# A change to a kernel

A Trainium2 kernel in raw Bass. Each change is traced through the code before it is run; then its result is given, and at the end why.

## The inputs

From the reference program:

~~~python
kernel_name = 'mk_xattn_ffn_d4_seqx_r8_530e8c'
~~~

The reference program's inputs, by name, type and shape:

~~~text
x: float32 [4, 256, 256]
itok_BxS_13_99985: int32 [4, 256]
ctx_2048: float32 [4, 256, 256]
L0_ffn_w1: float32 [682, 256]
L0_ffn_w3: float32 [682, 256]
L0_ffn_w2: float32 [256, 682]
L1_xattn_w: float32 [256]
L1_xattn_u: float32 [256]
L1_ffn_gate_weight: float32 [64, 256]
L1_ffn_inv_mapping: int32 [8, 8]
L1_ffn_mask_up_W: float32 [8, 256, 8]
L1_ffn_gate_W: float32 [8, 176, 256]
L1_ffn_gate_qa: float32 [8, 8, 8, 256]
L1_ffn_gate_qb: float32 [8, 8, 176, 8]
L1_ffn_gate_scale: float32 [8, 176]
L1_ffn_up_W: float32 [8, 176, 256]
L1_ffn_up_qa: float32 [8, 8, 8, 256]
L1_ffn_up_qb: float32 [8, 8, 176, 8]
L1_ffn_up_scale: float32 [8, 176]
L1_ffn_down_W: float32 [8, 256, 176]
L1_ffn_down_qa: float32 [8, 8, 8, 176]
L1_ffn_down_qb: float32 [8, 8, 256, 8]
L1_ffn_down_scale: float32 [8, 256]
L1_ffn_sh_gate_W: float32 [352, 256]
L1_ffn_sh_up_W: float32 [352, 256]
L1_ffn_sh_down_W: float32 [256, 352]
L2_xattn_Wq: float32 [256, 256]
L2_xattn_bq: float32 [256]
L2_xattn_Wkv: float32 [256, 512]
L2_xattn_bkv: float32 [512]
L2_xattn_Wp: float32 [256, 256]
L2_xattn_bp: float32 [256]
L2_ffn_w1: float32 [704, 256]
L2_ffn_w2: float32 [704, 256]
L2_ffn_w3: float32 [256, 704]
L3_xattn_Wq: float32 [256, 256]
L3_xattn_Wg: float32 [256, 256]
L3_xattn_bg: float32 [256]
L3_xattn_Wkv: float32 [512, 256]
L3_xattn_Wo: float32 [256, 256]
L3_ffn_gate_w: float32 [1024, 256]
L3_ffn_up_w: float32 [1024, 256]
L3_ffn_down_w: float32 [256, 1024]
~~~

## The kernel

This version passes the check below. Parts that the changes do not touch are left out, as marked.

~~~python
from contextlib import ExitStack
import math
import concourse.bass as bass
from concourse import mybir
ALU = mybir.AluOpType
ACT = mybir.ActivationFunctionType
AX = mybir.AxisListType
F32 = mybir.dt.float32
BF16 = mybir.dt.bfloat16
I32 = mybir.dt.int32
I16 = mybir.dt.int16
F32R = mybir.dt.float32r
P = 128
D = 256
KC = D // P
BATCH = 4
SEQ = 256
TOK = BATCH * SEQ
TT = TOK // P
HALF = 512
# ... lines 21 to 32 left out
HEADS = 16
HD = D // HEADS
# ... lines 35 to 43 left out
def build(nc, a, out, stop=None):
# ... lines 45 to 48 left out
    with ExitStack() as ctx:
        def sb(name, shape, dt=F32):
            return ctx.enter_context(nc.sbuf_tensor(name, shape, dt))
        def sem(name):
            return ctx.enter_context(nc.semaphore(name))
        ps = ctx.enter_context(nc.psum_tensor("ps", [P, 8, 512], F32))
# ... lines 55 to 57 left out
        sq = sb("sq", [P, KC, HALF])
# ... lines 59 to 65 left out
        ident_b = sb("ident_b", [P, P], BF16)
# ... lines 67 to 168 left out
        rt = dict(mx=c([TT]), sum=c([TT]), e=c([TT, NE]), sc=c([TT, NE + 2]), top=c([TT, 8]),
                  mr=c([TT, NE + 2]), wd=c([TT, NE]), wdT=c([TOK]), fl=c([TT, NE]), fm=c([TT, NE]),
                  gmx=c([TT * NF]), gt=c([TT, GATES]))
        moe = dict(xe=xc[:, 0], s=xc[:, 1], h=sq[:, 0, :], pack=sq[:, 1, :], wr=act_buf[:, :, :], sr=hid_buf[:, :, :],
# ... lines 173 to 176 left out
        q3 = c([TT, HEADS, 3, HD], BF16)
        k3 = c([TT, HEADS, 3, HD], BF16)
        k_end = c.at / 256
        q_s = c([HEADS, TOK], BF16)
        k_s = c([HEADS, TOK], BF16)
        v_tok = c([TT, D], BF16)
        q_tok = c([TT, D])
        k_tok = c([TT, D])
# ... lines 185 to 191 stand in the diff
        wq2 = c2([KC, D])
        bq_row = c2([D], parts=1)
        bk_row = c2([D], parts=1)
        wp2 = hid_buf[:, 1, :].rearrange("p (k n) -> p k n", k=KC)
        assert c.at / 256 <= late_at
# ... lines 197 to 202 stand in the diff
        wt_l2 = [c([KC, H2], F32R), c([KC, H2], F32R), c([6, D], F32R)]
        lx_nat = [c([KC, D]), c([KC, D]), c([KC, D]), c([4, D])]
        lx_t = [c([KC, D]), c([KC, D]), c([KC, D]), c([KC, 2 * D])]
        c3 = Cut(c.at / 256)
        xn_parts["l2"] = [c3([KC, TOK], F32R) for _ in range(2)]
        hid_parts["l2"] = c3([3, 2, HALF], F32R)
        assert c3.at / 256 <= late_at
        kf = c([TT, D])
# ... lines 211 to 233 left out
        dve_step, act_step, pool_step = sem("dve_step"), sem("act_step"), sem("pool_step")
        const_ready = sem("const_ready")
        load = {n: sem("load_" + n) for n in ("ctx", "x", "tid", "l0", "l1", "mu", "wku", "inv", "moe0", "moe1",
                                               "l2w", "l2x", "l2", "l3x", "bg", "l3")}
        turned, evac_act, evac_dve = sem("turned"), sem("evac_act"), sem("evac_dve")
        weights_fixed = sem("weights_fixed")
        x_ready = sem("x_ready")
        ln_mean, ln_xc, ln_sq, ln_var, ln_sd, ln_diag, ln_rows, xn_ready = (sem(n) for n in (
            "ln_mean", "ln_xc", "ln_sq", "ln_var", "ln_sd", "ln_diag", "ln_rows", "xn_ready"))
        hid_ready, act_ready, gated, hid_used, y_ready = (sem(n) for n in (
            "hid_ready", "act_ready", "gated", "hid_used", "y_ready"))
        xn_high, xn_low, hid_high, hid_low = (sem(n) for n in ("xn_high", "xn_low", "hid_high", "hid_low"))
        tern_part, tern_sum = sem("tern_part"), sem("tern_sum")
        mx_step = sem("mx_step")
        exp_in, exp_out = sem("exp_in"), sem("exp_out")
        wk_o, wk_e2, wk_p, wk_num = (sem(n) for n in ("wk_o", "wk_e2", "wk_p", "wk_num"))
        rt_logits, rt_wd, rt_wdt, rt_wdt_sb, rt_flat, rt_gt, rt_gatest, rt_gates_sb = (sem(n) for n in (
            "rt_logits", "rt_wd", "rt_wdt", "rt_wdt_sb", "rt_flat", "rt_gt", "rt_gatest", "rt_gates_sb"))
        moe_masked, moe_fixed, moe_turn_a, moe_turn_d, moe_ev_act, moe_ev_dve, slots_clear = (sem(n) for n in (
            "moe_masked", "moe_fixed", "moe_turn_a", "moe_turn_d", "moe_ev_act", "moe_ev_dve", "slots_clear"))
        moe_xh, moe_xl, moe_high = sem("moe_xh"), sem("moe_xl"), sem("moe_high")
        (moe_mu, moe_wrm, moe_srm, moe_xe, moe_wr, moe_sr, moe_a, moe_aw, moe_h, moe_s, moe_sm, moe_hg, moe_ad,
         moe_awd, moe_y, moe_x) = (sem(n) for n in (
             "moe_mu", "moe_wrm", "moe_srm", "moe_xe", "moe_wr", "moe_sr", "moe_a", "moe_aw", "moe_h", "moe_s",
             "moe_sm", "moe_hg", "moe_ad", "moe_awd", "moe_y", "moe_x"))
# ... lines 259 to 267 stand in the diff
            "lx_kv", "lx_min_r", "lx_exp_r", "lx_kf", "lx_v", "lx_sum", "lx_bd"))
        lx_qg, lx_qmin_r, lx_act, lx_qf, lx_att, lx_or, lx_x = (sem(n) for n in (
            "lx_qg", "lx_qmin_r", "lx_act", "lx_qf", "lx_att", "lx_or", "lx_x"))
        xt_turned, xt_copied, xq_ready, xq_turned, xq_copied = (sem(n) for n in (
            "xt_turned", "xt_copied", "xq_ready", "xq_turned", "xq_copied"))
        res_copied = sem("res_copied")
        m_gu, m_act, m_mul, m_h, m_ht, m_htc, m_o, m_res = (sem(n) for n in (
            "m_gu", "m_act", "m_mul", "m_h", "m_ht", "m_htc", "m_o", "m_res"))
        stored = [sem("stored_even"), sem("stored_odd")]
        groups = []
        def turn_in(rows, nat, dst, wait, fixed):
# ... lines 279 to 285 left out
            for r0, ws in todo:
                turns = [(P, w, k * 256 + j * P, nat[0:w, r0 // P + j, k * P:(k + 1) * P])
                         for k in range(KC) for j, w in enumerate(ws)]
                n = sum(ws)
# ... lines 290 to 335 left out
        def copied(g):
            n = sum(d == by_dve[g] for d in by_dve[0:g + 1])
# ... lines 338 to 359 left out
        def copy_out(eng, name, dve, part=None):
            for g in part_of(name, part):
# ... lines 362 to 364 left out
                for dst, m, col, step, n in groups[g][1]:
# ... lines 366 to 369 left out
                    else:
                        last = eng.activation(dst, src, ACT.Copy)
# ... lines 372 to 396 left out
        def ln_steps(n):
            if n < 6:
                return dict(mean=0, xc=0, sq=1, var=1, sd=2, diag=2, rows=2, xn=2, parts=2)
            if n == 6:
                return dict(mean=1, xc=1, sq=2, var=2, sd=3, diag=3, rows=4, xn=5, parts=5)
            return dict(mean=1, xc=1, sq=2, var=3, sd=4, diag=4, rows=5, xn=6, parts=7)
        def head_by_dve(n):
# ... lines 404 to 416 stand in the diff
            sp.dma_start(x_nat, a["x"].rearrange("b (c p) d -> p (b c) d", p=P)).then_inc(load["x"], 16)
            sp.dma_start(ctx_nat, a["ctx_2048"].rearrange("b (c p) d -> p (b c) d", p=P)).then_inc(load["ctx"], 16)
            sp.dma_start(tid, a["itok_BxS_13_99985"].rearrange("b s -> (b s)").partition_broadcast(P)
                         ).then_inc(load["tid"], 16)
            def rows_in(dst, src, s):
                full = src.shape[0] // P
                sp.dma_start(dst[:, 0:full, :], src[0:full * P, :].rearrange("(c p) d -> p c d", p=P)).then_inc(s, 16)
                if src.shape[0] % P:
                    sp.dma_start(dst[0:src.shape[0] % P, full, :], src[full * P:, :]).then_inc(s, 16)
# ... lines 426 to 429 left out
            sp.dma_start(gw_nat[0:NE, :], a["L1_ffn_gate_weight"]).then_inc(load["mu"], 16)
            for k in range(KC):
                sp.dma_start(mu_nat[:, k], a["L1_ffn_mask_up_W"][:, k * P:(k + 1) * P, :].rearrange("f p k -> p f k")
                             ).then_inc(load["mu"], 16)
            sp.dma_start(inv_row[0:NE], a["L1_ffn_inv_mapping"].rearrange("f k -> (f k)").partition_broadcast(NE)
# ... lines 435 to 439 left out
            def load_slot(f, s):
                b = slots[s]
                done = load[f"moe{s}"]
                f1 = bass.ds(f, 1)
                def go(dst, src, columns=False):
                    sp.dma_start(dst, src, allow_slow_non_contiguous=columns).then_inc(done, 16)
# ... lines 446 to 468 left out
            sp.wait_ge(x_ready, 2 * LN["wkv"] + 2)
            for n, d in (("L1_xattn_w", wk["w"]), ("L1_xattn_u", wk["u"])):
                sp.dma_start(d, a[n].rearrange("(k p) -> p k", p=P),
                             allow_slow_non_contiguous=True).then_inc(load["wku"], 16)
            sp.wait_ge(slots_clear, 1)
            load_slot(0, 0)
            load_slot(1, 1)
            with sp.Fori(1, NF // 2) as pair:
                for s in range(2):
                    sp.wait_ge(moe_turn_a, pair * 4 + (2 * s - 2))
                    sp.wait_ge(moe_turn_d, pair * 4 + (2 * s - 2))
                    load_slot(pair * 2 + s, s)
            sp.wait_ge(moe_x, 2 * NF + 1)
            bkv = a["L2_xattn_bkv"]
            for d, w in ((wkv2, a["L2_xattn_Wkv"]), (wq2, a["L2_xattn_Wq"])):
                sp.dma_start(d, w.rearrange("(k p) n -> p k n", p=P)).then_inc(load["l2w"], 16)
            sp.dma_start(bq_row, a["L2_xattn_bq"].unsqueeze(0)).then_inc(load["l2w"], 16)
            sp.dma_start(bk_row, bkv[0:D].unsqueeze(0)).then_inc(load["l2w"], 16)
            sp.wait_ge(x_ready, 2 * LN["l2x"] + 2)
            sp.dma_start(wp2, a["L2_xattn_Wp"].rearrange("(k p) n -> p k n", p=P)).then_inc(load["l2x"], 16)
            sp.dma_start(att_small["bvp"], bkv[D:2 * D].rearrange("(k p) -> p k", p=P),
# ... lines 490 to 495 stand in the diff
            sp.dma_start(bg, a["L3_xattn_bg"].rearrange("(k p) -> p k", p=P),
                             allow_slow_non_contiguous=True).then_inc(load["bg"], 16)
            rows = out.rearrange("b (c p) d -> (b c) p d", p=P)
            for t in range(TT):
                sp.wait_ge(m_res, t + 1)
                sp.dma_start(rows[t], res[:, t % 2, :]).then_inc(stored[t % 2], 16)
            for s in stored:
                sp.wait_ge(s, 16 * TT // 2)
        @block.gpsimd
        def _(pool):
# ... lines 506 to 516 left out
            step(pool.tensor_copy(ident_b[:, :], ident[:, :]))
            pool.sem_inc(const_ready, 1)
            hm = head_mask[:, :].rearrange("p (a b) -> p a b", a=P // HD)
            on = ones[:, :].rearrange("p (a b) -> p a b", a=P // HD)
            step(pool.affine_select(out=hm, in_=on, compare_op=ALU.is_ge, fill=0.0, base=0,
                                    pattern=[[-HD, P // HD], [0, HD]], channel_multiplier=1))
            step(pool.affine_select(out=hm, in_=hm, compare_op=ALU.is_ge, fill=0.0, base=HD - 1,
                                    pattern=[[HD, P // HD], [0, HD]], channel_multiplier=-1))
# ... lines 525 to 544 left out
            pool.sem_inc(const_ready, 1)
# ... lines 546 to 551 left out
            pool.sem_inc(slots_clear, 1)
# ... lines 553 to 564 left out
        def _(pe):
            def mm(o, l, r, start, stop):
                return pe.matmul(o, l, r, start=start, stop=stop)
            def ln_mean_of(name, h):
# ... lines 569 to 573 left out
                for k in range(KC):
                    last = mm(ps[:, ln_bank(name, h), :], mean_w[:, :], x_t[:, k, tok(h)], k == 0, k == KC - 1)
                last.then_inc(ln_mean, 1)
            def ln_var_of(name, h):
# ... lines 578 to 581 left out
                for j in range(4):
                    for k in range(KC):
                        last = mm(ps[:, ln_bank(name, h) + 1, j:j + 1], sq[:, k, j * P:(j + 1) * P], mean_w[:, 0:1],
                                  k == 0, k == KC - 1)
                last.then_inc(ln_var, 1)
            def ln_rows_of(name, h):
                pe.wait_ge(ln_diag, 2 * LN[name] + h + 1)
                mm(ps[:, ln_bank(name, h) + 1, :], ones[:, :], rsd_diag[:, :, :].rearrange("p a b -> p (a b)"), True,
# ... lines 590 to 644 left out
            def ternary(n):
# ... lines 646 to 648 left out
                mm(ps[:, 7, 0:6], ones[:, :], tern_s[n - 1][:, 0:6], True, True).then_inc(tern_sum, 1)
# ... lines 650 to 727 left out
            def correction(f, s, h):
# ... lines 729 to 736 left out
                mm(ps[:, 7, :], rep_r[0:GATES, :], g[1], False, True).then_inc(moe_wrm, 1)
# ... lines 738 to 745 left out
                mm(ps[:, 7, :], sc_rep_r[0:GATES, :], g[1], False, True).then_inc(moe_srm, 1)
            def in_parts(o, w, h, start, stop):
                m = w.shape[2] // KC
                for k in range(KC):
                    for i, j in ((0, 0), (0, 1), (1, 0)):
                        last = mm(o, w[:, i, k * m:(k + 1) * m], moe["xe_parts"][:, h, j, k, :],
# ... lines 752 to 760 left out
            def inner(f, s, h, last_expert):
# ... lines 762 to 773 left out
                mm(ps[:, 2, :], b["qbT"][0:64, :], aw[0:64, :], False, True).then_inc(moe_h, 1)
                mm(ps[:, 3, :], b["qbT"][64:128, :], aw[64:128, :], False, True).then_inc(moe_h, 1)
                mm(ps[0:PACK, 4, :], b["qb_restT"], aw, False, True).then_inc(moe_h, 1)
            def down_codes(f, s, h):
                n = f * 2 + h
                pe.wait_ge(moe_hg, n * 2 + 2)
                mm(ps[0:64, 2, :], slots[s]["dqaT"], moe["h"], True, False)
                mm(ps[0:64, 2, :], slots[s]["dqa_restT"][64:PACK, :], moe["pack"][64:PACK, :], False, True
                   ).then_inc(moe_ad, 1)
            def result_first(f, s, h):
                n = f * 2 + h
                pe.wait_ge(moe_x, n + 1)
                for o in range(KC):
                    mm(ps[:, 5 + o, :], slots[s]["dT"][:, o * P:(o + 1) * P], moe["h"], True, False)
            def result_second(f, s, h):
                n = f * 2 + h
                pe.wait_ge(moe_awd, n + 1)
                for o in range(KC):
                    last = mm(ps[:, 5 + o, :], slots[s]["packT"][0:PACK, o * P:(o + 1) * P], moe["pack"][0:PACK, :],
                              False, True)
                last.then_inc(moe_y, 1)
            def unit(f, s, h, final):
                ahead = (f, s, 1) if h == 0 else (f + 1, 1 - s, 0)
                inner(f, s, h, final)
                if not final or h == 0:
                    correction(*ahead)
                down_codes(f, s, h)
                if not final:
# ... lines 802 to 804 left out
                if not final or h == 0:
# ... lines 806 to 809 left out
            with pe.Fori(0, NF // 2 - 1) as pair:
# ... lines 811 to 820 left out
            for n in range(2 * TT):
# ... lines 822 to 832 left out
                for k in range(KC):
                    mm(o, src[:, k, t * P:(t + 1) * P], w[:, k, 0:D], k == 0, False)
                mm(o, ones[0:1, :], row, False, True).then_inc(pj_ready, 1)
            for h in range(TH):
                for o in range(KC):
                    n = 2 * h + o
                    bnk = (4, 5, 6, 7)[n]
                    for k in range(KC):
                        last = mm(ps[:, bnk, :], wkv2[:, k, D + o * P:D + (o + 1) * P], ctx_t[:, k, tok(h)],
                                  k == 0, k == KC - 1)
                    last.then_inc(v_ready, 1)
            for n in range(2 * HEADS):
# ... lines 845 to 852 left out
                for t in range(TT):
                    last = pe.transpose(o[0:3 * HD, t * P:(t + 1) * P],
                                        src[:, t, n % HEADS].rearrange("p a b -> p (a b)"), ident_b[:, :])
                last.then_inc(head_turned, 1)
            pe.wait_ge(vn_ready, 1)
            for k in range(KC):
                o = ps[:, 2 + k, :].bitcast(BF16)
                for t in range(TT):
                    last = pe.transpose(o[:, t * P:(t + 1) * P], vn_t[:, k, t * P:(t + 1) * P], ident_b[:, :])
# ... lines 862 to 911 stand in the diff
                    for j in range(4):
                        last = pe.transpose(ps[:, 2 * h + k, j * P:(j + 1) * P],
                                            o_tok[:, 4 * h + j, k * P:(k + 1) * P], ident[:, :])
                    last.then_inc(ot_turned, 1)
            for h in range(TH):
                pe.wait_ge(ot_copied, 2 * h + 2)
                for o in range(KC):
                    for k in range(KC):
                        last = mm(ps[:, 4 + 2 * h + o, :], wp2[:, k, o * P:(o + 1) * P], o_t[:, k, tok(h)],
# ... lines 921 to 933 left out
            for t in range(TT):
# ... lines 935 to 940 left out
                for j in range(2):
                    for k in range(KC):
                        last = mm(ps[:, 2 * j + t % 2, 0:D], ctx_t[:, k, t * P:(t + 1) * P],
# ... lines 944 to 947 left out
            for b in range(BATCH):
                for m in range(KC):
                    for j in range(2):
                        t = 2 * b + j
                        last = mm(ps[:, b, m * (P + 1):(m + 1) * (P + 1)], kf[:, t, m * P:(m + 1) * P], v1[:, t, m, :],
# ... lines 953 to 956 left out
            def batch(b):
                return slice(b * SEQ, (b + 1) * SEQ)
            def query_and_gate(b):
# ... lines 960 to 962 left out
                for j in range(2):
                    for o in range(KC):
                        for k in range(KC):
                            last = mm(ps[:, j, o * SEQ:(o + 1) * SEQ], lx_t[j][:, k, o * P:(o + 1) * P],
# ... lines 967 to 969 left out
            for b in range(BATCH):
                pe.wait_ge(lx_qf, b + 1)
                for j, w in enumerate((bd, dd)):
                    for m in range(KC):
                        last = mm(ps[:, 2 + j, m * SEQ:(m + 1) * SEQ], w[:, b, m, :], lx_q[:, b % 2, m, :], True, True)
# ... lines 975 to 981 left out
                for o in range(KC):
                    for k in range(KC):
                        last = mm(ps[:, 4, o * SEQ:(o + 1) * SEQ], lx_t[2][:, k, o * P:(o + 1) * P],
# ... lines 985 to 1014 left out
            def gate_up(t):
# ... lines 1016 to 1018 left out
                for i in range(4):
                    j, c2_ = divmod(i, 2)
# ... lines 1021 to 1054 left out
        def _(act):
            def ln_sq_of(name, h):
# ... lines 1057 to 1060 left out
                act.activation(sq[:, :, :], xc[:, h], ACT.Square).then_inc(ln_sq, 1)
# ... lines 1062 to 1066 left out
            def ln_high(name, h):
                if name in SPLIT:
                    act.wait_ge(xn_ready, 2 * LN[name] + h + 1)
                    act.activation(xn_parts[name][0][:, :, tok(h)], xn_t[:, :, tok(h)], ACT.Copy).then_inc(xn_high, 1)
# ... lines 1071 to 1077 left out
            def ffn(s, func, scale=None):
                at = ln_steps(s["n"])
                for h in range(TH):
                    norm = INSIDE[s["name"]][h]
                    for i in range(s["n"]):
# ... lines 1083 to 1087 left out
                        act.activation(act_buf[0:r, u % 2, :], ps[0:r, 2 * (u % 2), :], func,
                                       scale=1.0 if scale is None else scale[0:r, :]).then_inc(act_ready, 1)
                        if s["split"] and i:
                            hidden_high(s, h, i - 1)
                        if norm and i == at["sq"]:
# ... lines 1093 to 1111 left out
            for k in range(KC):
                for j, names in enumerate((("e1", "e2"), ("e3", "e4"))):
                    for i, nm in enumerate(names):
                        if nm == "e2":
                            act.wait_ge(wk_e2, k + 1)
                        else:
                            act.wait_ge(exp_in, 3 * k + (1 if nm == "e1" else 3))
                        act.activation(wk[nm], wk[nm], ACT.Exp).then_inc(exp_out, 1)
# ... lines 1120 to 1122 left out
            def copy_first(f, s):
                b = slots[s]
                act.wait_ge(moe_turn_a, f * 2 + 1)
                act.activation(b["qaT"][:, 0, :], ps[:, 1, 0:256], ACT.Copy)
                act.activation(b["dqa_restT"][0:PACK], ps[0:PACK, 1, 320:384], ACT.Copy)
                act.activation(b["dqaT"], ps[:, 1, 256:320], ACT.Copy).then_inc(moe_ev_act, 1)
            def copy_second(f, s):
                b = slots[s]
                act.wait_ge(moe_turn_a, f * 2 + 2)
                act.activation(b["restT"][:, 0, :], ps[:, 1, 0:KC * PACK], ACT.Copy)
                act.activation(b["qbT"], ps[:, 1, 256:384], ACT.Copy)
                act.activation(b["qb_restT"], ps[:, 1, 384:384 + PACK], ACT.Copy).then_inc(moe_ev_act, 1)
# ... lines 1135 to 1137 left out
            act.activation(rt["e"], rt["e"], ACT.Exp).then_inc(exp_out, 1)
            act.wait_ge(rt_wdt, 1)
            act.activation(rt["wdT"][0:NE, :].rearrange("p (a b) -> p a b", a=2), ps[0:NE, 1:3, :], ACT.Copy
                           ).then_inc(rt_wdt_sb, 1)
            act.wait_ge(exp_in, 8)
            act.activation(rt["fm"], rt["fm"], ACT.Exp).then_inc(exp_out, 1)
            act.wait_ge(rt_gatest, 1)
            act.activation(gate_parts[0:GATES, 0, :].rearrange("p (a b) -> p a b", a=2), ps[0:GATES, 1:3, :],
                           ACT.Copy).then_inc(rt_gates_sb, 1)
            def spread(f, s, h):
                n = f * 2 + h
                act.wait_ge(moe_wrm, n + 1)
                act.activation(moe["wr"][:, h, :], ps[:, 7, :], ACT.Copy).then_inc(moe_wr, 1)
                act.wait_ge(moe_srm, n + 1)
                act.activation(moe["sr"][:, h, :], ps[:, 7, :], ACT.Copy).then_inc(moe_sr, 1)
            def x_high(f, s, h):
                act.wait_ge(moe_xe, f * 2 + (h + 1))
                act.activation(moe["xe_parts"][:, h, 0], moe["xe"], ACT.Copy).then_inc(moe_xh, 1)
            def unit(f, s, h, final):
# ... lines 1157 to 1161 left out
                if not final or h == 0:
# ... lines 1163 to 1165 left out
                if not final:
# ... lines 1167 to 1169 left out
            with act.Fori(0, NF // 2 - 1) as pair:
# ... lines 1171 to 1178 left out
            for n in range(2 * TT):
# ... lines 1180 to 1183 left out
                if n < TT:
                    act.activation(k_tok[:, t, :], ps[:, n % 4, 0:D], ACT.Copy).then_inc(pj_used, 1)
                else:
                    act.activation(q_tok[:, t, :], ps[:, n % 4, 0:D], ACT.Copy, scale=1.0 / math.sqrt(HD)
                                   ).then_inc(pj_used, 1)
            for n in range(2 * HEADS):
                if not head_by_dve(n):
                    act.wait_ge(head_turned, n + 1)
                    if n and head_by_dve(n - 1):
                        act.wait_ge(head_copied, n)
# ... lines 1194 to 1225 stand in the diff
            ln_high("l2", 0)
            copy_out(act, "l2", False, (1, 2))
            ffn(l2, ACT.Sigmoid)
            copy_out(act, "lx", False)
            ln_sq_of("l3x", 1)
            for t in range(TT):
                if t == TT // 2:
                    ln_sd_of("l3x", 1)
                act.wait_ge(lx_kv, 2 * t + 2)
                act.activation(v1[:, t, :, 0:P], ps[:, 2 + t % 2, 0:D].rearrange("p (m n) -> p m n", m=KC), ACT.Copy
# ... lines 1236 to 1239 left out
                act.activation(lx_exp[:, t % 2, :], lx_min[:, t % 2, :], ACT.Exp).then_inc(lx_exp_r, 1)
            act.wait_ge(load["bg"], 16)
            for b in range(BATCH):
                act.wait_ge(lx_qmin_r, b + 1)
                act.activation(lx_qmin[:, b % 2], lx_qmin[:, b % 2], ACT.Exp).then_inc(lx_act, 1)
# ... lines 1245 to 1247 left out
                for o in range(KC):
                    last = act.activation(lx_gate[:, b % 2, o, :], ps[:, 1, o * SEQ:(o + 1) * SEQ], ACT.Sigmoid,
                                          bias=bg[:, o:o + 1])
# ... lines 1251 to 1255 left out
            for n in range(4, 8):
                h, k = divmod(n - 4, 2)
                act.wait_ge(xt_turned, n + 1)
                act.activation(x_tok[:, 4 * h:4 * h + 4, k * P:(k + 1) * P],
                               ps[:, n - 4, :].rearrange("p (t d) -> p t d", t=4), ACT.Copy).then_inc(res_copied, 1)
            for n in range(4):
                h, k = divmod(n, 2)
                act.wait_ge(xq_turned, n + 1)
                act.activation(xq_t[:, k, tok(h)], ps[:, 4 + k, :], ACT.Copy).then_inc(xq_copied, 1)
# ... lines 1265 to 1269 left out
            def hidden_copied(t):
# ... lines 1271 to 1273 left out
                act.activation(hq_t[:, t % 2].rearrange("p a b -> p (a b)").rearrange("p (a b) -> p a b", a=2), ps[:, 4:6, :],
                               ACT.Copy).then_inc(m_htc, 1)
# ... lines 1276 to 1281 left out
        def _(dve):
# ... lines 1283 to 1288 left out
            TS, TTN, STT = dve.tensor_scalar, dve.tensor_tensor, dve.scalar_tensor_tensor
            def b3(v, n):
                return v.unsqueeze(2).to_broadcast([P, v.shape[1], n])
# ... lines 1292 to 1296 left out
            def ln_diag_of(name, h):
                n = 2 * LN[name] + h
                dve.wait_ge(ln_sd, n + 1)
                step(dve.reciprocal(rsd[:, h, :], sd[:, h, :]))
# ... lines 1301 to 1361 left out
            def ternary(ws, h, st, tmp, wait, n):
# ... lines 1363 to 1366 left out
                def piece(i):
# ... lines 1368 to 1397 left out
                    if i == TERN_SUM + 4:
                        dve.sem_inc(weights_fixed, 1)
# ... lines 1400 to 1415 left out
            dve.sem_inc(x_ready, 2)
# ... lines 1417 to 1440 left out
            for k in range(KC):
# ... lines 1442 to 1454 left out
                dve.sem_inc(wk_o, 1)
                step(STT(W["e1"], o0, w, o1, ALU.add, ALU.subtract))
                dve.sem_inc(exp_in, 1)
# ... lines 1458 to 1460 left out
                dve.sem_inc(exp_in, 2)
# ... lines 1462 to 1468 left out
                dve.sem_inc(wk_p, 1)
# ... lines 1470 to 1525 left out
            dve.sem_inc(exp_in, 1)
            copy_second(0, 0)
            dve.wait_ge(exp_out, 9)
            step(dve.tensor_reduce(R["sum"], R["e"], AX.X, ALU.add))
# ... lines 1530 to 1546 left out
            dve.sem_inc(exp_in, 1)
# ... lines 1548 to 1584 left out
            def unit(f, s, h, final, round_):
# ... lines 1586 to 1600 left out
                if not final or h == 0:
# ... lines 1602 to 1604 left out
                if not final or h == 0:
                    x_low(*ahead)
                if not final:
                    (copy_first, copy_second)[h](f + 1, 1 - s)
                if not final or h == 0:
                    weighted_codes(*ahead)
                if not final and h == 0:
# ... lines 1612 to 1618 left out
            dve.sem_inc(moe_x, 1)
# ... lines 1620 to 1625 left out
            with dve.Fori(0, NF // 2 - 1) as pair:
# ... lines 1627 to 1635 left out
            dve.sem_inc(weights_fixed, 1)
# ... lines 1637 to 1641 left out
            A = att_small
            ln_diag_of("l2x", 1)
            ln_xn_of("l2x", 1)
            def split_heads(is_q, h):
                dve.wait_ge(pj_used, is_q * TT + 4 * h + 4)
                half = slice(4 * HEADS * h, 4 * HEADS * (h + 1))
                s_ = (A["sq"].rearrange("p t h -> p (t h)") if is_q else A["sk"])[:, half]
                amax, inv = A["amax"][:, half], A["inv"][:, half]
                v = (q_tok if is_q else k_tok)[:, 4 * h:4 * h + 4, :].rearrange("p t (h d) -> p (t h) d", d=HD)
                o = (q3 if is_q else k3)[:, 4 * h:4 * h + 4].rearrange("p t h c d -> p (t h) c d")
                step(dve.tensor_reduce(amax, v, AX.X, ALU.max, apply_absolute_value=True))
                step(TS(s_, amax, 1.0 / 127.0, 1e-8, ALU.mult, ALU.max))
                step(dve.reciprocal(inv, s_))
                step(TTN(v, v, b3(inv, HD), ALU.mult))
                if is_q:
                    step(TS(v, v, ROUND, None, ALU.add))
                    for c_ in range(3):
                        last = TS(o[:, :, c_, :], v, ROUND, None, ALU.subtract)
                else:
                    step(TS(v, v, ROUND, ROUND, ALU.add, ALU.subtract))
                    step(TTN(v, v, b3(s_, HD), ALU.mult))
# ... lines 1663 to 1674 left out
            for h in range(TH):
                for o in range(KC):
                    dve.wait_ge(v_ready, 2 * h + o + 1)
                    step(TS(v_t[:, o, tok(h)], ps[:, 4 + 2 * h + o, :], A["bvp"][:, o:o + 1], None, ALU.add))
            step(dve.tensor_reduce(A["vmax"], v_t, AX.X, ALU.max, apply_absolute_value=True))
            step(TS(A["sv"], A["vmax"], 1.0 / 127.0, 1e-8, ALU.mult, ALU.max))
            step(dve.reciprocal(A["vinv"], A["sv"]))
            for o in range(KC):
                step(TS(v_t[:, o, :], v_t[:, o, :], A["vinv"][:, o:o + 1], ROUND, ALU.mult, ALU.add))
            TS(vn_t, v_t, ROUND, None, ALU.subtract).then_inc(vn_ready, 1)
            for n in range(2 * HEADS):
                if head_by_dve(n):
                    dve.wait_ge(head_turned, n + 1)
                    dve.wait_ge(head_copied, n)
                    dst = (k_s, q_s)[n // HEADS]
                    dve.tensor_copy(dst[0:3 * HD, n % HEADS, :], ps[0:3 * HD, n % 2, :].bitcast(BF16)
                                    ).then_inc(head_copied, 1)
            for k in range(KC):
# ... lines 1693 to 1729 stand in the diff
                TS(o_t[:, k, tok(h)], ps[:, n, :], A["sv"][:, k:k + 1], None, ALU.mult).then_inc(ot_copied, 1)
            for h in range(TH):
                dve.wait_ge(att_done, h + 1)
                for o in range(KC):
                    last = STT(x_t[:, o, tok(h)], ps[:, 4 + 2 * h + o, :], A["bpp"][:, o:o + 1], x_t[:, o, tok(h)],
                               ALU.add, ALU.add)
                    if o == 0:
# ... lines 1737 to 1748 left out
            for t in range(TT):
# ... lines 1750 to 1755 left out
                TS(lx_min[:, t % 2, :], ps[:, t % 2, 0:D], 0.0, None, ALU.min).then_inc(lx_min_r, 1)
                dve.wait_ge(lx_exp_r, t + 1)
                STT(kf[:, t, :], ps[:, t % 2, 0:D], 0.0, lx_exp[:, t % 2, :], ALU.max, ALU.add).then_inc(lx_kf, 1)
            for b in range(BATCH):
                dve.wait_ge(lx_sum, b + 1)
                for m in range(KC):
                    c0 = m * (P + 1)
                    step(TTN(bd[:, b, m, :], ps[:, b, c0:c0 + P], head_mask[:, :], ALU.mult))
                    step(TS(dd[:, b, m, :], head_mask[:, :], ps[:, b, c0 + P:c0 + P + 1], None, ALU.mult))
            dve.sem_inc(lx_bd, 1)
            def query_negative(b):
# ... lines 1767 to 1769 left out
                TS(lx_qmin[:, b % 2], ps[:, 0, :].rearrange("p (k t) -> p k t", k=KC), 0.0, None, ALU.min
# ... lines 1771 to 1779 left out
            for b in range(BATCH):
                dve.wait_ge(lx_att, b + 1)
                step(TS(lx_den, ps[:, 3, :].rearrange("p (k t) -> p k t", k=KC), 1e-6, None, ALU.add))
                step(dve.reciprocal(lx_den, lx_den))
# ... lines 1784 to 1795 left out
                if b % 2:
                    dve.wait_ge(lx_x, b + 1)
                    dve.sem_inc(x_ready, 1)
# ... lines 1799 to 1857 left out
~~~

## The check

Each version is built for the chip and then run in the instruction-level simulator with its race detector on. The run must end, and the outputs must be finite and agree with the reference within bounds. A version can fail by a data race, a semaphore race, a deadlock, NaN or inf, wrong values, a read of memory that it has not written, or a refusal by the build. The simulator fills memory that was never written with NaN and refuses most reads of bytes that still belong to an earlier tile.

## Change 1, to the kernel above

~~~diff
--- before.py
+++ after.py
@@ -185,7 +185,7 @@
         v_t = xc[:, :, :, :].rearrange("p h k t -> p (h k t)").rearrange("p (k t) -> p k t", k=KC)
         vn_t = sq[:, :, :].rearrange("p k t -> p (k t)").bitcast(BF16).rearrange("p (k t) -> p k t", k=KC)
         att_small = dict(amax=c([TT * HEADS]), inv=c([TT * HEADS]), sq=c([TT, HEADS]), sk=c([TT * HEADS]),
-                         z=c([TT, HEADS]), rz=c([HEADS]), nm=c([2]), bias=c([2]), sv=c([KC]), vinv=c([KC]),
+                         z=c([TT, HEADS]), rz=c([HEADS]), nm=c([3]), bias=c([3]), sv=c([KC]), vinv=c([KC]),
                          vmax=c([KC]), bvp=c([KC]), bpp=c([KC]), vout=c([KC]))
         c2 = Cut(0)
         wkv2 = c2([KC, 2 * D])
@@ -197,6 +197,7 @@
         c2 = Cut(0)
         att_y = xc[:, :, :, :].rearrange("p h k t -> p (h k t)").bitcast(I16).rearrange("p (s t) -> p s t", t=TOK)
         att_pt = c2([4, TT, P], BF16)
+        att_yt = c2([4, TT, P], I16)
         assert c2.at / 256 <= k_end
         o_tok, o_t = q_tok, k_tok.rearrange("p a b -> p (a b)").rearrange("p (k t) -> p k t", k=KC)
         c = Cut(0)
@@ -259,9 +260,10 @@
         pj_ready, pj_used, v_ready, qk_split, head_turned, head_copied = (sem(n) for n in (
             "pj_ready", "pj_used", "v_ready", "qk_split", "head_turned", "head_copied"))
         vn_ready, vn_turned, v_copied = sem("vn_ready"), sem("vn_turned"), sem("v_copied")
-        att_s, att_max, att_bias, att_exp, att_t, att_copied_act, att_copied_dve, att_o, att_o_used = (
-            sem(n) for n in ("att_s", "att_max", "att_bias", "att_exp", "att_t", "att_copied_act",
-                             "att_copied_dve", "att_o", "att_o_used"))
+        att_s, att_max, att_bias, att_exp, att_copied_act, att_copied_dve, att_v, att_o_used = (
+            sem(n) for n in ("att_s", "att_max", "att_bias", "att_exp", "att_copied_act",
+                             "att_copied_dve", "att_v", "att_o_used"))
+        att_t = [sem(f"att_t{i}") for i in range(4)]
         att_rz = sem("att_rz")
         ot_turned, ot_copied, att_done = sem("ot_turned"), sem("ot_copied"), sem("att_done")
         lx_kv, lx_min_r, lx_exp_r, lx_kf, lx_v, lx_sum, lx_bd = (sem(n) for n in (
@@ -404,13 +406,17 @@
             return n >= 2 * HEADS - 14 and n % 2 == 1
         def tok(h):
             return slice(h * HALF, (h + 1) * HALF)
-        def probs_by_dve(j):
-            return j % 8 in (0, 1, 3, 4, 6)
-        def probs_copied(t, u):
-            mine = probs_by_dve(u % HEADS)
-            a_tile = sum(probs_by_dve(j) == mine for j in range(HEADS))
-            here = sum(probs_by_dve(j) == mine for j in range(u % HEADS + 1))
-            return (att_copied_dve if mine else att_copied_act), (t + u // HEADS) * a_tile + here
+        UNITS = TT * HEADS
+        PROBS_LAG, VALUES_LAG = 3, 5
+        def score_banks(u):
+            return slice(2 * (u % 3), 2 * (u % 3) + 2)
+        def probs_by_dve(u):
+            return u % 3 != 2
+        def probs_copied(u):
+            mine = probs_by_dve(u)
+            return (att_copied_dve if mine else att_copied_act), sum(probs_by_dve(j) == mine for j in range(u + 1))
+        def turned_back(u):
+            return att_t[u % 4], 16 * (u // 4 + 1)
         block = ctx.enter_context(nc.Block())
         @block.sync
         def _(sp):
@@ -490,6 +496,12 @@
                              allow_slow_non_contiguous=True).then_inc(load["l2x"], 16)
             sp.dma_start(att_small["bpp"], a["L2_xattn_bp"].rearrange("(k p) -> p k", p=P),
                              allow_slow_non_contiguous=True).then_inc(load["l2x"], 16)
+            for u in range(UNITS):
+                sp.wait_ge(att_exp, u + 1)
+                if u >= 4:
+                    sp.wait_ge(*probs_copied(u - 4))
+                sp.dma_start_transpose(att_yt[:, u % 4].bitcast(BF16), att_y[:, u % 4, :].bitcast(BF16)
+                                       ).then_inc(att_t[u % 4], 16)
             sp.wait_ge(x_ready, 2 * LN["l2"] + 2)
             for w, n in zip(lx_nat, ("L3_xattn_Wq", "L3_xattn_Wg", "L3_xattn_Wo", "L3_xattn_Wkv")):
                 rows_in(w, a[n], load["l3x"])
@@ -862,50 +874,29 @@
                 last.then_inc(vn_turned, 1)
             pe.wait_ge(head_copied, 2 * HEADS)
             pe.wait_ge(v_copied, KC)
-            def scores(t, i):
-                t, i = t + i // HEADS, i % HEADS
+            def scores(u):
+                t, i = divmod(u, HEADS)
+                if u >= 3:
+                    pe.wait_ge(att_exp, u - 2)
                 for kh in range(2):
-                    last = mm(ps[:, 2 * (i % 2) + kh, :], q_s[0:3 * HD, i, bass.ds(t * P, P)],
+                    last = mm(ps[:, 2 * (u % 3) + kh, :], q_s[0:3 * HD, i, t * P:(t + 1) * P],
                               k_s[0:3 * HD, i, kh * 512:(kh + 1) * 512], True, True)
                 last.then_inc(att_s, 1)
-            def turn_probs(t, j):
-                pe.wait_ge(att_exp, t * HEADS + (j + 1))
-                if not (isinstance(t, int) and t * HEADS + j < 2):
-                    pe.wait_ge(*probs_copied(t, j - 2))
-                o = ps[:, 4 + j % 2, :].bitcast(BF16)
-                y = att_y[:, j % 4, :].bitcast(BF16)
+            def values(u):
+                t, j = divmod(u, HEADS)
+                pe.wait_ge(*probs_copied(u))
+                if j == 0 and t >= 2:
+                    pe.wait_ge(att_o_used, t - 1)
                 for k in range(TT):
-                    last = pe.transpose(o[:, k * P:(k + 1) * P], y[:, k * P:(k + 1) * P], ident_b[:, :])
-                last.then_inc(att_t, 1)
-            def values(t, j):
-                pe.wait_ge(*probs_copied(t, j))
-                if j == 0:
-                    pe.wait_ge(att_o_used, t + 1)
-                for k in range(TT):
-                    last = mm(ps[:, 6, j * HD:(j + 1) * HD], att_pt[:, j % 4, k, :],
+                    last = mm(ps[:, 6 + t % 2, j * HD:(j + 1) * HD], att_pt[:, u % 4, k, :],
                               v_tok[:, k, j * HD:(j + 1) * HD], k == 0, k == TT - 1)
-                if j == HEADS - 1:
-                    last.then_inc(att_o, 1)
-            def query_tile(t, final):
-                for i in range(4, HEADS + 4):
-                    if i < HEADS or not final:
-                        pe.wait_ge(att_exp, t * HEADS + (i - 1))
-                        scores(t, i)
-                    values(t, i - 4)
-                    if i - 2 < HEADS or not final:
-                        turn_probs(t, i - 2)
-            scores(0, 0)
-            scores(0, 1)
-            pe.wait_ge(att_exp, 1)
-            scores(0, 2)
-            turn_probs(0, 0)
-            pe.wait_ge(att_exp, 2)
-            scores(0, 3)
-            turn_probs(0, 1)
-            with pe.Fori(0, TT - 1) as t:
-                query_tile(t, False)
-            query_tile(TT - 1, True)
-            pe.wait_ge(att_o_used, TT + 1)
+                last.then_inc(att_v, 1)
+            for u in range(UNITS + VALUES_LAG):
+                if u < UNITS:
+                    scores(u)
+                if u >= VALUES_LAG:
+                    values(u - VALUES_LAG)
+            pe.wait_ge(att_o_used, TT)
             pe.wait_ge(load["l2x"], 16 * 3)
             for h in range(TH):
                 for k in range(KC):
@@ -1194,32 +1185,26 @@
                     dst = (k_s, q_s)[n // HEADS]
                     act.activation(dst[0:3 * HD, n % HEADS, :], ps[0:3 * HD, n % 2, :].bitcast(BF16), ACT.Copy
                                    ).then_inc(head_copied, 1)
-            def exponentials(t, i):
-                act.wait_ge(att_bias, t * HEADS + (i + 1))
-                if not (isinstance(t, int) and t * HEADS + i < 4):
-                    act.wait_ge(att_t, t * HEADS + (i - 3))
-                t, i = t + i // HEADS, i % HEADS
-                act.activation(att_y[:, i % 4, :].rearrange("p (a b) -> p a b", a=2),
-                               ps[:, 2 * (i % 2):2 * (i % 2) + 2, :], ACT.Exp,
-                               bias=att_small["bias"][:, i % 2:i % 2 + 1],
-                               scale=att_small["sq"][:, bass.ds(t, 1), i],
-                               accum_out=att_small["z"][:, bass.ds(t, 1), i]).then_inc(att_exp, 1)
-            def probs_copy(t, j):
-                if not probs_by_dve(j % HEADS):
-                    act.wait_ge(att_t, t * HEADS + (j + 1))
-                    act.activation(att_pt[:, j % 4].rearrange("p a b -> p (a b)"),
-                                   ps[:, 4 + j % 2, :].bitcast(I16), ACT.Copy).then_inc(att_copied_act, 1)
-            def query_tile(t, final):
-                for i in range(4, HEADS + 3 if final else HEADS + 4):
-                    if i < HEADS or not final:
-                        exponentials(t, i)
-                    probs_copy(t, i - 3)
-            for i in range(4):
-                exponentials(0, i)
-            probs_copy(0, 0)
-            with act.Fori(0, TT - 1) as t:
-                query_tile(t, False)
-            query_tile(TT - 1, True)
+            def exponentials(u):
+                t, i = divmod(u, HEADS)
+                act.wait_ge(att_bias, u + 1)
+                if u >= 4:
+                    act.wait_ge(*turned_back(u - 4))
+                act.activation(att_y[:, u % 4, :].rearrange("p (a b) -> p a b", a=2), ps[:, score_banks(u), :], ACT.Exp,
+                               bias=att_small["bias"][:, u % 3:u % 3 + 1], scale=att_small["sq"][:, t, i:i + 1],
+                               accum_out=att_small["z"][:, t, i:i + 1]).then_inc(att_exp, 1)
+            def probs_copy(u):
+                if not probs_by_dve(u):
+                    act.wait_ge(*turned_back(u))
+                    if u >= 4:
+                        act.wait_ge(att_v, u - 3)
+                    act.activation(att_pt[:, u % 4].rearrange("p a b -> p (a b)"),
+                                   att_yt[:, u % 4].rearrange("p a b -> p (a b)"), ACT.Copy).then_inc(att_copied_act, 1)
+            for u in range(UNITS + PROBS_LAG):
+                if u < UNITS:
+                    exponentials(u)
+                if u >= PROBS_LAG:
+                    probs_copy(u - PROBS_LAG)
             ln_sq_of("l2", 0)
             copy_out(act, "l2", False, (0, 2))
             ln_sd_of("l2", 0)
@@ -1693,37 +1678,37 @@
                 dve.wait_ge(vn_turned, k + 1)
                 dve.tensor_copy(v_tok[:, :, k * P:(k + 1) * P],
                                 ps[:, 2 + k, :].bitcast(BF16).rearrange("p (t d) -> p t d", t=TT)).then_inc(v_copied, 1)
-            def row_bias(t, i):
-                n, b = t * HEADS + (i + 1), i % 2
-                dve.wait_ge(att_s, n)
-                dve.tensor_reduce(A["nm"][:, b:b + 1], ps[:, 2 * b:2 * b + 2, :], AX.XY, ALU.max, negate=True
+            def row_bias(u):
+                t, i = divmod(u, HEADS)
+                b = u % 3
+                dve.wait_ge(att_s, u + 1)
+                dve.tensor_reduce(A["nm"][:, b:b + 1], ps[:, score_banks(u), :], AX.XY, ALU.max, negate=True
                                   ).then_inc(att_max, 1)
-                dve.wait_ge(att_max, n)
-                TS(A["bias"][:, b:b + 1], A["nm"][:, b:b + 1], A["sq"][:, bass.ds(t + i // HEADS, 1), i % HEADS],
+                dve.wait_ge(att_max, u + 1)
+                TS(A["bias"][:, b:b + 1], A["nm"][:, b:b + 1], A["sq"][:, t, i:i + 1],
                    math.log(255.0), ALU.mult, ALU.add).then_inc(att_bias, 1)
-            def probs_copy(t, j):
-                if probs_by_dve(j % HEADS):
-                    dve.wait_ge(att_t, t * HEADS + (j + 1))
-                    dve.tensor_copy(att_pt[:, j % 4].rearrange("p a b -> p (a b)"),
-                                    ps[:, 4 + j % 2, :].bitcast(I16)).then_inc(att_copied_dve, 1)
-            def query_tile(t, final):
-                for i in range(4, HEADS + 3 if final else HEADS + 4):
-                    if i < HEADS or not final:
-                        row_bias(t, i)
-                    probs_copy(t, i - 3)
-                dve.wait_ge(att_o, t + 1)
-                dve.reciprocal(A["rz"], A["z"][:, bass.ds(t, 1), :].rearrange("p a h -> p (a h)")).then_inc(att_rz, 1)
+            def probs_copy(u):
+                if probs_by_dve(u):
+                    dve.wait_ge(*turned_back(u))
+                    if u >= 4:
+                        dve.wait_ge(att_v, u - 3)
+                    dve.tensor_copy(att_pt[:, u % 4].rearrange("p a b -> p (a b)"),
+                                    att_yt[:, u % 4].rearrange("p a b -> p (a b)")).then_inc(att_copied_dve, 1)
+            def tile_out(t):
+                dve.wait_ge(att_v, (t + 1) * HEADS)
+                dve.reciprocal(A["rz"], A["z"][:, t, :]).then_inc(att_rz, 1)
                 dve.wait_ge(att_rz, t + 1)
-                TTN(o_tok[:, bass.ds(t, 1), :].rearrange("p a (h d) -> p (a h) d", d=HD),
-                    ps[:, 6, 0:D].rearrange("p (h d) -> p h d", d=HD), b3(A["rz"], HD), ALU.mult
+                TTN(o_tok[:, t, :].rearrange("p (h d) -> p h d", d=HD),
+                    ps[:, 6 + t % 2, 0:D].rearrange("p (h d) -> p h d", d=HD), b3(A["rz"], HD), ALU.mult
                     ).then_inc(att_o_used, 1)
-            dve.sem_inc(att_o_used, 1)
-            for i in range(4):
-                row_bias(0, i)
-            probs_copy(0, 0)
-            with dve.Fori(0, TT - 1) as t:
-                query_tile(t, False)
-            query_tile(TT - 1, True)
+            for u in range(UNITS + PROBS_LAG):
+                if u < UNITS:
+                    row_bias(u)
+                if u >= PROBS_LAG:
+                    probs_copy(u - PROBS_LAG)
+                if HEADS <= u < UNITS and u % HEADS == HEADS // 2:
+                    tile_out(u // HEADS - 1)
+            tile_out(TT - 1)
             for n in range(4):
                 h, k = divmod(n, 2)
                 dve.wait_ge(ot_turned, n + 1)
~~~

### Trace

1. The diff, in its order.
 - `att_small`: `nm` and `bias` grow from 2 to 3 floats each.
 - `att_yt = c2([4, TT, P], I16)` is new, behind `att_pt` in the cut from 0.
 - Semaphores: `att_o` and the single `att_t` go; `att_v` and four `att_t{i}` come.
 - Helpers: score banks `2*(u%3)`, copy split `u % 3 != 2`, `turned_back(u)` = `att_t[u % 4]` at `16*(u//4+1)`.
 - SP: 128 DMA transposes, `att_y` slot to `att_yt` slot.
 - PE: `scores` in banks 0 to 5, no probability transposes, `values` in bank `6 + t % 2`, unrolled loops.
 - ACT and DVE: `exponentials`, `probs_copy`, `row_bias` by flat `u`, and `tile_out` placed late.

2. Space. `att_pt` is 4*8*128*2 = 8192 B per partition and `att_yt` is another 8192 B. `q3` and `k3` are each 8*16*3*16*2 = 12288 B and both are cut before `k_end`. So `k_end` covers at least 24576 B against 16384 B, and `assert c2.at / 256 <= k_end` holds. `att_small` grows by 8 B; `late_at` is left out, so that total cannot be formed.

3. Are the bytes under `att_yt` dead? They lie in the region of `q3` and `k3`. PE reads the projection weights and the split heads before `pe.wait_ge(head_copied, 2 * HEADS)`, and `scores(0)` follows. SP issues the first transpose after `sp.wait_ge(att_exp, 1)`, which follows `att_bias`, `att_s` and that PE point. The writers of `q3`/`k3` precede PE's head transposes. Closed. `q_s`, `k_s`, `v_tok` lie above `k_end`.

4. Source slots. `att_y` views `xc`: 2*2*512 floats = 8192 B = 4 slots of 1024 I16. `exponentials(u)` for u >= 4 waits `turned_back(u - 4)`: u = 4 waits `att_t[0] >= 16`, u = 70 waits `att_t[2] >= 16*17` = 272, where DMAs 2, 6, ..., 66 are 17 transfers. u = 127 waits `att_t[3] >= 16*31`, from DMAs 3 to 123. The numbers agree. The older content of `xc`, `v_t`, is last read before `vn_ready`, which PE awaited.

5. Can two DMAs on one semaphore mix increments? The Trainium skill's DMA page warns that two in-flight DMAs sharing a semaphore can satisfy a wait early. DMA u+4 waits `probs_copied(u)`, and that copy itself waited for the full count of DMA u. One transfer per semaphore is in flight, and there is one semaphore per slot. That closes the semaphore race, and it also protects `att_yt` from being overwritten before its copy has read it.

6. Copy counts. DVE copies u = 0, 1, 3, 4, 6, ...; ACT copies 2, 5, 8. `probs_copied(4)` is DVE count 4 (0, 1, 3, 4); `probs_copied(5)` is ACT count 2. Each counter has one incrementing engine in ascending u. `probs_copy(u)` waits `att_v >= u - 3`, which means `values(u-4)` is complete, so `att_pt[u%4]` is free even when the prior writer was the other engine. `values(u)` waits `probs_copied(u)`. Good.

7. Legality of the transpose. It issues from SP (HWDGE), the dtype is viewed as BF16 (2 bytes), there are 128 partitions, and it goes SBUF to SBUF. The slots are 2048 B apart from offset 8192, so 32-byte alignment holds within the cut. There is no cast, since both sides are bitcast. No other transposing stream appears in the printed lines, and no remote write. Input [128, 1024], output [128, 8, 128]: the needed result is `yt[p,k,q] = y[q, k*128+p]`, the same as the removed `pe.transpose` per k. Splitting the 1024 transposed rows as (k p) gives exactly this. The Trainium skill does not say how a three-dimensional output is blocked, so some risk stays here.

8. Does the integer data survive? `att_y` is I16 from Exp with bias log 255, values 0 to 255. The transpose moves raw halves, and both copies read `att_yt` as I16 and write BF16, exact up to 255. All operands are in SBUF, legal for both engines, and the narrow-PSUM-write rule is not touched.

9. PSUM score banks. `scores(u)` writes banks 2*(u%3) and +1. u = 0, 1, 2 take banks 0-1, 2-3, 4-5 with no `att_exp` wait. Banks 0 and 1 were read by head copies (`head_copied` 32), 2 and 3 by the V copies (`v_copied`), 4 and 5 by `v_t` writes before `vn_ready`. All were awaited. u = 3 waits `att_exp >= 1`, so `exp(0)` has finished, and that instruction follows DVE's reduction through `att_bias`. DVE and ACT reads of one bank are therefore ordered. u = 127 waits 125, `exp(124)`, the same bank pair (124%3 = 127%3 = 1).

10. `bias[u%3]` and `nm[u%3]`. `row_bias(u)` waits `att_s >= u+1`; `scores(u)` waited for `exp(u-3)`. So ACT has finished reading the old bias, and the old TS has read `nm`. Between the reduction and TS, `dve.wait_ge(att_max, u + 1)` orders the read after write. The scale and `z` operands remain [P,1].

11. Output banks. Each head's first matmul clears flags of its bank, but other heads' groups there are finished, so their data stays. Tile 2 reuses bank 6: `values(32)` waits `att_o_used >= 1`. `tile_out(0)` runs at u = 24 after `att_v >= 16`. PE writes bank 7 for tile 1 while DVE reads bank 6. At tile 7, `values(112)` waits `att_o_used >= 6`, tile 5, bank 7. With the initial `dve.sem_inc` gone, PE's final wait is `TT` = 8, and the `tile_out` calls are u = 24, 40, ..., 120 (seven) plus the last, eight in all.

12. Is `rz` overwritten while `TTN(t)` reads it? `values` of tile t+1 waits only for tile t-1. However, between the two `tile_out` calls DVE runs about 16 `row_bias` calls whose `att_max` DVE itself awaits, and the skill's PSUM page gives VectorE a strict FIFO queue. The completed later instructions stand behind `TTN(t)`. The `z` read follows `att_v`, which follows all 16 exponentials. Closed.

13. Deadlock. At iteration u, DVE's `row_bias(u)` needs `scores(u)`, which needs `exp(u-3)` and, on PE's queue, `values(u-6)`, hence `copy(u-6)`, issued at iteration u-3. `exp(u)` needs DMA u-4, which needs `exp(u-4)` and `copy(u-8)`. `copy(u-3)` needs DMA u-3 and `values(u-7)`, on PE at iteration u-2 behind `scores(u-2)`, which needs `exp(u-5)`. Every edge goes to earlier work. In the tail, u = 128 to 130 make copies 125 to 127 and PE's 128 to 132 make values 123 to 127. `tile_out(0)` at u = 24 needs `values(15)`, on PE at iteration 20. No cycle.

14. SP order. The `l2x` loads are issued before the transpose loop, and PE awaits them after attention. The next SP wait is for `x_ready` of `l2`, which follows attention anyway. Nothing printed during attention needs a later SP load. The four new `att_t` and `att_v` replace two semaphores, net three.

15. Weighing. No race, count error or cycle was found. The riskiest new access is the transpose writing `att_yt[:, u % 4]`, closed by `sp.wait_ge(*probs_copied(u - 4))` and `turned_back`. What remains is the builder's acceptance and block order of the three-dimensional output, and the unseen `late_at`. The forecast is a pass.

Verdict before the run: it passes the check (chance of passing: 80 in 100).

### Result

The version passed the check. It also gave the right result on a Trainium2 chip.

## Why change 1 passed

A near version deadlocked:

~~~text
DeadlockException: Deadlock detected!
simulate(): machine quiescent with 44 timeline(s) still parked — deadlock:
  core 0 I-2811: parked on SemWait { wait: SyncWait { sync_type: semaphore, id: 201, ant_name: Some("att_o_used"), wait_mode: sem_ge_imm, wait_value: Some(1), wait_reg: None }, receive_overhead_ns: 29 }
  core 0 I-2830: parked on Devic
~~~

From that version to this one (the hunks that bear on the fault; 4 others are left out):

~~~diff
--- before.py
+++ after.py
@@ -1708,8 +1707,7 @@
                 if u >= PROBS_LAG:
                     probs_copy(u - PROBS_LAG)
-                if u >= 2 * HEADS and u % HEADS == HEADS // 2:
-                    tile_out(u // HEADS - 2)
-            for t in range(TT - 2, TT):
-                tile_out(t)
+                if HEADS <= u < UNITS and u % HEADS == HEADS // 2:
+                    tile_out(u // HEADS - 1)
+            tile_out(TT - 1)
             for n in range(4):
                 h, k = divmod(n, 2)
~~~

It could most easily have broken on the two-way dependency between PE and DVE over output banks 6 and 7. `values(32)` starts tile 2 in bank 6 and waits `att_o_used >= 1`. PE issues it in iteration 37, right after `scores(37)`. In the passing version `if HEADS <= u < UNITS and u % HEADS == HEADS // 2:` runs `tile_out(0)` in DVE iteration 24, which needs only `values(15)`, from PE iteration 20. For t = 0 to 5, `tile_out(t)` stands in DVE iteration 16t + 24, and PE needs it in iteration 16t + 37.

The near version used `if u >= 2 * HEADS and u % HEADS == HEADS // 2:`, so `tile_out(0)` stood in iteration 40. DVE must pass `row_bias(38)` first, whose scores stand behind `values(32)` on PE, and that waits for `tile_out(0)`: a cycle. The message's wait on `att_o_used` with value 1 fits that wait; I-2811 is likely in `values(32)`: the message does not name it, but in the printed version only `values(32)` waits for that value.

The rule, from the code: an in-order queue must not wait for work that another queue places behind a wait for the first queue's later output.

The trace in hindsight. Step 11 with step 13 decided it: `values(32)` needs one increment and "`tile_out(0)` runs at u = 24". Step 13 tested only what `tile_out(0)` needs, not the return edge to PE iteration 37, so "Every edge goes to earlier work" was true but not fully shown.

Step 12 is false in "about 16 `row_bias` calls": that holds from u = 24 to 40, but between `tile_out(6)` at 120 and the last `tile_out(7)` there are 7, u = 121 to 127.

Step 7 guessed the block order of the three-dimensional transpose output; the simulator and chip results settle it. The build settles `late_at` in step 2. Step 3 partly rested on the left-out start of the cut holding `q3` and `k3`.

To carry over. When in-order engine loops are unrolled with lags, write for each bank hand-back both iteration numbers, the releasing one and the waiting one, and check that the releasing engine can reach its own without output queued behind the wait.
